# A change to a kernel

A Trainium2 kernel in raw Bass. Each change is traced through the code before it is run; then its result is given, and at the end why.

## The inputs

From the reference program:

~~~python
kernel_name = 'mk_adaln_d2_jaxref_r8_ba14d4'
~~~

The reference program's inputs, by name, type and shape:

~~~text
L0_attn_x: float32 [32, 256, 128]
L0_attn_Wq: float32 [128, 128]
L0_attn_Wk: float32 [128, 128]
L0_attn_Wv: float32 [128, 128]
L0_attn_Wo: float32 [128, 128]
L0_attn_ln_g: float32 [128]
L0_attn_ln_b: float32 [128]
L0_attn_head_scales: float32 [8]
L0_attn_head_dirs: float32 [8, 3]
L0_ffn_gate_w: bfloat16 [32, 128]
L0_ffn_bias: float32 [32]
L0_ffn_W1: bfloat16 [32, 128, 64]
L0_ffn_W3: bfloat16 [32, 128, 64]
L0_ffn_W2: bfloat16 [32, 64, 128]
L0_ffn_sw1: bfloat16 [64, 128]
L0_ffn_sw3: bfloat16 [64, 128]
L0_ffn_sw2: bfloat16 [128, 64]
L0_c: float32 [32, 128]
L0_wmod: float32 [128, 768]
L1_attn_Wk: float32 [128, 128]
L1_attn_bk: float32 [128]
L1_attn_Wq: float32 [128, 128]
L1_attn_bq: float32 [128]
L1_attn_Wv: float32 [128, 128]
L1_attn_bv: float32 [128]
L1_attn_Wbeta: float32 [16, 128]
L1_attn_bbeta: float32 [16]
L1_attn_conv_k: float32 [128, 4]
L1_attn_conv_q: float32 [128, 4]
L1_attn_conv_v: float32 [128, 4]
L1_attn_rms_w: float32 [8]
L1_attn_Wout: float32 [128, 128]
L1_attn_bout: float32 [128]
L1_ffn_norm_scale: float32 [128]
L1_ffn_w_router: float32 [8, 128]
L1_ffn_w_up: float32 [8, 704, 128]
L1_ffn_w_down: float32 [8, 128, 352]
L1_c: float32 [32, 128]
L1_wmod: float32 [128, 768]
~~~

## The kernel

This version passes the check below. Parts that the changes do not touch are left out, as marked.

~~~python
from contextlib import ExitStack
import numpy as np
import concourse.bass as bass
from concourse import mybir
F32 = mybir.dt.float32
BF16 = mybir.dt.bfloat16
U32 = mybir.dt.uint32
ALU = mybir.AluOpType
ACT = mybir.ActivationFunctionType
AX = mybir.AxisListType
B, T, D = 32, 256, 128
N = B * T
LN_EPS = 1e-5
RMS_EPS = 1e-6
CH = 512
NCH = N // CH
BPC = CH // T
H0, DH0 = 8, 16
GROUPS, PER = 2, 4
SLOT = 32
KB = T // SLOT
NEG = -1e30
SCALE0 = 1.0 / DH0 ** 0.5
GEO_D = 3
E0, I0, K0, CAP = 32, 64, 4, 2 * 512 * 4 // 32
H1, DH1, CONV = 16, 8, 4
# ... lines 27 to 33 stand in the diff
    f = {}
    f["ident"] = np.eye(128)
    f["center"] = np.eye(128) - 1.0 / 128
    f["mean"] = np.full((128, 128), 1.0 / 128)
    half = DH0 // 2
    inv = (1.0 / np.float32(10000.0) ** (np.arange(0, DH0, 2, dtype=np.float32) / np.float32(DH0))).astype(np.float32)
    freqs = np.outer(np.arange(T, dtype=np.float32), inv).astype(np.float32).astype(np.float64)
    cos, sin = np.zeros((128, T)), np.zeros((128, T))
    for i in range(128):
        cos[i] = np.cos(freqs[:, i % half])
        sin[i] = np.sin(freqs[:, i % half]) * (-1 if i % DH0 < half else 1)
    f["rope"] = np.concatenate([cos, sin], axis=1)
# ... lines 46 to 60 left out
    for half in range(2):
        f[f"head_sum{half}"] = (h[:, None] == (m % H1)[None, :]) & (m // H1 == half)[None, :]
# ... lines 63 to 70 left out
    f["iota"] = np.broadcast_to(np.arange(TILES1, dtype=np.float64), (128, TILES1))
# ... lines 72 to 75 left out
    f["choice_row"] = 128.0 * (tile + choice * (N // 128) + 1.0).reshape(1, -1) + p[:, None]
    f = {k: np.ascontiguousarray(v, dtype=np.float32) for k, v in f.items()}
    b = {}
    b["spread_bf"] = (p % (2 * SLOT) < SLOT)[:, None] & (slot[:, None] == slot[None, :])
    late = slot[:, None] < np.arange(2 * SLOT)[None, :]
    own, none = np.where(late, NEG, 0.0), np.zeros((128, SLOT))
    b["mask_pair"] = np.concatenate([own, none, own[:, 0:SLOT]], axis=1)
    b["mask_turned"] = np.tile(np.where(slot[:, None] > np.arange(SLOT)[None, :], NEG, 0.0), (1, 2))
    b = {k: np.ascontiguousarray(v, dtype=np.float32) for k, v in b.items()}
# ... lines 85 to 96 left out
class Scope(ExitStack):
# ... lines 98 to 101 left out
    def sb(self, name, shape, dt=F32):
        return self.enter_context(self.nc.sbuf_tensor(f"{self.name}_{name}", shape, dt))
    def ps(self, name, shape=(128, 512), dt=F32):
        return self.enter_context(self.nc.psum_tensor(f"{self.name}_{name}", list(shape), dt))
    def sems(self, names, tag=""):
        made = {n: self.nc.alloc_semaphore(f"{self.name}_{n}{tag}") for n in names.split()}
        self.taken += made.values()
        return Named(made)
# ... lines 110 to 113 left out
    def block(self, drain=True):
        while Scope.retired:
            self.nc.clear_and_free_semaphores(Scope.retired.pop())
        return self.enter_context(self.nc.Block(no_gpsimd_drain=not drain))
# ... lines 118 to 122 left out
def refine_roots(nc, dve, y, t, v, made, at):
    if at:
        dve.wait_ge(made, at)
    nc.vector.scalar_tensor_tensor(t, y, Rstd.CUBE, y, ALU.mult, ALU.mult).then_inc(made, 1)
    dve.wait_ge(made, at + 1)
    nc.vector.tensor_tensor(t, t, v, ALU.mult).then_inc(made, 1)
    dve.wait_ge(made, at + 2)
    nc.vector.scalar_tensor_tensor(t, t, -1.25 / Rstd.CUBE, t, ALU.add, ALU.mult).then_inc(made, 1)
    dve.wait_ge(made, at + 3)
    nc.vector.scalar_tensor_tensor(y, t, 1.875, y, ALU.add, ALU.mult).then_inc(made, 1)
    dve.wait_ge(made, at + 4)
    nc.vector.scalar_tensor_tensor(t, y, -0.5, y, ALU.mult, ALU.mult).then_inc(made, 1)
    dve.wait_ge(made, at + 5)
    nc.vector.tensor_tensor(t, t, v, ALU.mult).then_inc(made, 1)
    dve.wait_ge(made, at + 6)
    nc.vector.scalar_tensor_tensor(y, t, 1.5, y, ALU.add, ALU.mult).then_inc(made, 1)
# ... lines 139 to 142 left out
def load_phase(nc, dram, g):
# ... lines 144 to 146 left out
    with Scope(nc, "load") as s:
        rows = s.sb("rows", [128, 4, PAR, TILES, D])
# ... lines 149 to 169 left out
        c = s.sems("ln_in stats moments v guess newton shift c_in wmod0_in wmod1_in tables_in tables_bf_in silu_done"
                   " mod_done mod_read abs_done sign_done sign_scaled mod_ready")
        k = [s.sems("rows_in0 rows_in1 rows_in2 rows_in3 unit by_channel modulated by_token unit2 by_channel2 xn x_turned passed", par) for par in range(PAR)]
        block = s.block()
        x_rows = dram["x"].rearrange("b t c -> (b t) c")
        cols = lambda i, par: bass.ds(i * (PAR * CH) + par * CH, CH)
        both = range(PAR)
# ... lines 177 to 258 left out
        def _(act):
            def modulate(i):
                for par in both:
# ... lines 262 to 265 left out
                    for j in range(BPC):
                        b = batch(i, par, j)
                        last = nc.scalar.activation(h[:, i % 3, par, j * T:(j + 1) * T], channel[par][:, j * T:(j + 1) * T],
                                                    ACT.Identity, scale=g.mod[:, 0, 1, bass.ds(b, 1)],
# ... lines 270 to 300 left out
        def _(dve):
# ... lines 302 to 346 left out
            def modulation(layer):
# ... lines 348 to 350 left out
                for part in range(2):
                    nc.vector.tensor_scalar(g.mod[:, layer, 3 * part + 1, :], g.mod[:, layer, 3 * part + 1, :],
                                            1.0, None, ALU.add)
                    gate = g.mod[:, layer, 3 * part + 2, :]
# ... lines 355 to 402 left out
WIDE = tuple(T - SLOT * n for n in range(KB))
# ... lines 404 to 407 left out
PAIRS, HALF = PER // 2, 2 * SLOT
PAIR_OFF = [SLOT * (2 * (n // 2) * (n // 2 + 1) + n % 2 * (2 * (n // 2) + 2)) for n in range(KB + 1)]
def attention_phase(nc, dram, g):
    with Scope(nc, "attn") as s:
# ... lines 412 to 430 left out
        turned = s.sb("turned", [128, GROUPS, KB * T])
# ... lines 432 to 440 left out
        k = s.sems("w_in cleared signed ones share_ready qk_made v_made rows_made crossed sines straight qk_ready q_diag v_turned"
# ... lines 442 to 444 left out
        by_unit = [s.sems("made max_read exped", n) for n in range(NU + 1)]
# ... lines 446 to 449 left out
        both = range(GROUPS)
# ... lines 451 to 466 left out
        def _(pe):
# ... lines 468 to 487 left out
            def scores(b, par, u):
# ... lines 489 to 493 left out
                for n, c, size in odd:
                    for gr, side, rows, out in quarters:
                        two = S[out, gr, c - size:c + size].rearrange("p (n j) -> p n j", n=2)
                        nc.tensor.matmul(two[:, :, size - 2 * SLOT:size], g.t("spread_bf")[rows, out],
                                         g.t("mask_pair")[rows, :].rearrange("p (n j) -> p n j", n=2),
                                         start=n == odd[0][0], stop=False, skip_group_check=True,
                                         tile_position=(HALF * gr, HALF * side))
                for n, c, size in UNITS[u]:
                    for gr, side, rows, out in quarters:
                        seen = SLOT * (n + 1) if n in TRIMMED else size
                        last = nc.tensor.matmul(S[out, gr, c:c + seen], q_diag[rows, par, n, of_side[side]], kk[rows, par, 0:seen],
                                                start=False, stop=n == UNITS[u][-1][0], skip_group_check=True,
                                                tile_position=(HALF * gr, HALF * side))
                last.then_inc(by_unit[u].made, 1)
            def geo(b, par, u, parts):
# ... lines 509 to 514 left out
                for group in (starts[0:2], starts[2:]):
                    apart = group[1] - group[0] if len(group) == 2 else SLOT
                    for gr, side, rows, out in quarters:
                        if group:
                            own = S[out, gr, group[0]:group[0] + len(group) * apart].rearrange("p (n j) -> p n j", n=len(group))
                            nc.tensor.matmul(own[:, :, 0:SLOT], g.t("spread_bf")[rows, out],
                                             g.t("mask_turned")[rows, 0:len(group) * SLOT].rearrange("p (n j) -> p n j", j=SLOT),
                                             start=u != C and group[0] == starts[0], stop=False, skip_group_check=True,
                                             tile_position=(HALF * gr, HALF * side))
# ... lines 524 to 528 left out
                last.then_inc(by_unit[u].made, 1)
# ... lines 530 to 581 left out
        def _(act):
            act.wait_ge(k.cleared, 3)
            def geo_exps(b, u, parts):
                S = buffer(b, u)
                act.wait_ge(by_unit[u].made, b + 1)
# ... lines 587 to 605 left out
            def gate(b):
# ... lines 607 to 627 left out
        def _(dve):
# ... lines 629 to 638 left out
            def front_moving(b, par):
# ... lines 640 to 644 left out
                if b > 1:
                    dve.wait_ge(by_unit[B_].made, b - 1)
                nc.vector.scalar_tensor_tensor(query_rows[:, par, :], q_rows_ps[:, 0:T], g.t("row_cap")[:, 0:1], run_max[:, :],
                                               ALU.min, ALU.mult).then_inc(k.moving, 1)
            def read_max(b, u):
                S = buffer(b, u)
                dve.wait_ge(by_unit[C if u == 2 else u].made, b + 1)
# ... lines 652 to 720 left out
        def _(pool):
# ... lines 722 to 741 left out
            def rotate(b, par):
# ... lines 743 to 747 left out
                if b > 1:
                    pool.wait_ge(k.rows_made, b - 1)
                    pool.wait_ge(k.q_diag, b - 1)
                    for u in (1, 2):
                        pool.wait_ge(by_unit[u].made, b - 1)
# ... lines 753 to 758 left out
            def spread_queries(b, par):
                pool.wait_ge(k.qk_ready, b + 1)
                if b > 1:
                    for u in (1, 2):
                        pool.wait_ge(by_unit[u].made, b - 1)
# ... lines 764 to 769 left out
            def spread_keys(b, par):
                pool.wait_ge(k.keys_copied, b + 1)
                if b > 1:
                    pool.wait_ge(by_unit[B_].made, b - 1)
# ... lines 774 to 808 left out
TILES = CH // 128
ROW = D + E0
def route_phase(nc, dram, g):
# ... lines 812 to 817 left out
    with Scope(nc, "route") as s:
# ... lines 819 to 822 left out
        before = s.sb("before", [128, 128], BF16)
# ... lines 824 to 833 left out
        rows = s.sb("rows", [128, 2, SIDE, ROW])
# ... lines 835 to 857 left out
        c = s.sems("w_in experts_in zeroed consts cleared zero_out centered squared var var_turned v guess newton inv unit modulated"
                   " logits turned score rows_read route mask placed counted owned slot spread off by_slot slots_added"
                   " slots_done held tail by_slot_rest")
        rows_out = [s.sems("rows_out", n).rows_out for n in range(2)]
# ... lines 862 to 868 left out
        half = lambda par: slice(par * CH, (par + 1) * CH)
# ... lines 870 to 892 left out
        def _(pe):
# ... lines 894 to 906 left out
            def score_and_turn(i):
# ... lines 908 to 914 left out
                last.then_inc(c.turned, 1)
# ... lines 916 to 962 left out
        def _(act):
# ... lines 964 to 980 left out
            def copy_rows(i):
                act.wait_ge(c.turned, i + 1)
                if i > 1:
                    act.wait_ge(rows_out[i % 2], 16 * (i // 2))
                nc.scalar.activation(rows[:, i % 2, :, 0:D], var[:, :].rearrange("p (j c) -> p j c", c=D), ACT.Copy).then_inc(c.rows_read, 1)
# ... lines 986 to 1030 left out
        def _(dve):
# ... lines 1032 to 1035 left out
            nc.vector.tensor_copy(before[:, :], g.t("before")).then_inc(c.consts, 1)
# ... lines 1037 to 1126 left out
            nc.vector.tensor_scalar(free[:, :], held[:, 0, :], -1.0, 1.0, ALU.mult, ALU.add).then_inc(c.tail, 1)
            nc.vector.scalar_tensor_tensor(held[:, 1, :], held[:, 2, :], 128.0, held[:, 1, :], ALU.mult, ALU.add)\
                .then_inc(c.tail, 1)
            dve.wait_ge(c.tail, 2)
            nc.vector.scalar_tensor_tensor(held[:, 1, :], free[:, :], g.t("past"), held[:, 1, :], ALU.mult, ALU.add)\
                .then_inc(c.tail, 1)
            dve.wait_ge(c.tail, 3)
            nc.vector.tensor_copy(g.slot_token[:, :], held[:, 1, :])
def experts_phase(nc, dram, g):
    LAST = E0 // PAR - 1
    AHEAD = 8
    with Scope(nc, "exp") as s:
# ... lines 1139 to 1142 left out
        rows = s.sb("rows", [128, E0 * ROW])
        y = s.sb("y", [128, E0 * D])
        xgT = s.sb("xgT", [128, PAR, 128])
        gate = s.sb("gate", [I0, PAR, 128])
        hid = s.sb("hid", [I0, PAR, 128])
        gate_s = s.sb("gate_s", [I0, CH])
        hid_s = s.sb("hid_s", [I0, CH])
        turned = s.ps("turned")
        up = [s.ps(f"up{n}") for n in range(2)]
        down = [s.ps(f"down{n}") for n in range(2)]
        gate_ps, val_ps, shared = s.ps("gate_ps"), s.ps("val_ps"), s.ps("shared")
        c = s.sems("sw_ready w13 w2 turned x_copied up gate hid down y up_s gate_s hid_s shared x_done added0 added1")
        gathered = [s.sems("gathered", n).gathered for n in range(LAST + 1)]
# ... lines 1156 to 1177 left out
        def _(pe):
            def turn(i):
                pe.wait_ge(gathered[i], 16 * PAR)
                pe.wait_ge(c.x_copied, i)
# ... lines 1182 to 1184 left out
                last.then_inc(c.turned, 1)
            def make_up(i):
                pe.wait_ge(c.x_copied, i + 1)
                if i > 1:
                    pe.wait_ge(c.hid, i - 1)
# ... lines 1190 to 1194 left out
                last.then_inc(c.up, 1)
            def make_down(i):
                pe.wait_ge(c.hid, i + 1)
# ... lines 1198 to 1202 left out
                last.then_inc(c.down, 1)
            def shared_up(i):
                pe.wait_ge(c.hid_s, i)
                nc.tensor.matmul(gate_ps[0:I0, :], sw[:, 0, :], g.xnT[:, chunk(i)], start=True, stop=True)
                nc.tensor.matmul(val_ps[0:I0, :], sw[:, 1, :], g.xnT[:, chunk(i)], start=True, stop=True).then_inc(c.up_s, 1)
# ... lines 1208 to 1227 left out
        def _(act):
            def copy_x(i):
                act.wait_ge(c.turned, i + 1)
                act.wait_ge(c.up, i)
                nc.scalar.activation(xgT[:, :, :].rearrange("p n t -> p (n t)"), turned[:, 0:PAR * 128], ACT.Copy).then_inc(c.x_copied, 1)
            def silu(i):
                act.wait_ge(c.up, i + 1)
                act.wait_ge(c.hid, i)
                nc.scalar.activation(gate[:, :, :].rearrange("p n t -> p (n t)"), up[i % 2][0:I0, 0:PAR * 128], ACT.Silu)\
                    .then_inc(c.gate, 1)
            def shared_silu(i):
                act.wait_ge(c.up_s, i + 1)
                act.wait_ge(c.hid_s, i)
                nc.scalar.activation(gate_s[:, :], gate_ps[0:I0, :], ACT.Silu).then_inc(c.gate_s, 1)
            nc.scalar.activation(sw2[:, :], g.sw2_bf[:, :], ACT.Copy).then_inc(c.sw_ready, 1)
            nc.scalar.activation(w2[:, :, :], g.w2_bf[:, :, :], ACT.Copy).then_inc(c.w2, 1)
# ... lines 1244 to 1251 left out
        def _(dve):
            nc.vector.tensor_copy(sw[:, :, :], g.sw_bf[:, :, :]).then_inc(c.sw_ready, 1)
            nc.vector.tensor_copy(w13[:, :, :], g.w13_bf[:, :, :]).then_inc(c.w13, 1)
            def hidden(i):
                dve.wait_ge(c.gate, i + 1)
                dve.wait_ge(c.down, i)
                nc.vector.tensor_tensor(hid[:, :, :].rearrange("p n t -> p (n t)"), gate[:, :, :].rearrange("p n t -> p (n t)"),
                                        up[i % 2][0:I0, PAR * 128:2 * PAR * 128], ALU.mult).then_inc(c.hid, 1)
            def output(i):
                dve.wait_ge(c.down, i + 1)
# ... lines 1262 to 1265 left out
            def shared_hidden(i):
                dve.wait_ge(c.gate_s, i + 1)
                dve.wait_ge(c.shared, i)
                nc.vector.tensor_tensor(hid_s[:, :], gate_s[:, :], val_ps[0:I0, :], ALU.mult).then_inc(c.hid_s, 1)
# ... lines 1270 to 1287 left out
GT = 8
def project_phase(nc, dram, g):
# ... lines 1290 to 1294 left out
    with Scope(nc, "proj") as s:
# ... lines 1296 to 1319 left out
        made = [s.ps(f"made{n}") for n in range(4)]
        sums = s.ps("sums", (128, 512))
        wide = s.ps("wide")
        c = s.sems("w_in wide zeroed picks stats moments norm_v own guess newton shift length inv_made scale_made"
                   " tap_sum v_ready")
        k = [s.sems("rows_even rows_odd summed turned x_added x_even x_odd by_token unit by_channel modulated made0 made1 made2 made3"
# ... lines 1326 to 1330 left out
        both = range(PAR)
# ... lines 1332 to 1376 left out
        def _(pe):
            def turn(i):
                for par in both:
# ... lines 1380 to 1384 left out
                    last.then_inc(k[par].turned, 1)
# ... lines 1386 to 1398 left out
            def make_k(i):
                for par in both:
# ... lines 1401 to 1403 left out
                    nc.tensor.matmul(made[par][:, :], w[:, 0, :], moving(i, par), start=True, stop=True).then_inc(k[par].made0, 1)
# ... lines 1405 to 1435 left out
            def widen(i, n):
# ... lines 1437 to 1445 left out
                for half in halves:
                    for par in both:
                        last = nc.tensor.matmul(widened(n, par)[:, half * T:(half + 1) * T], pick[group(n, par), half, :],
                                                inv[group(n, par), :], start=True, stop=True,
                                                tile_position=(group(n, par).start, 0))
# ... lines 1451 to 1556 left out
        def _(dve):
# ... lines 1558 to 1575 left out
            def add_experts(i):
                for par in both:
                    dve.wait_ge(k[par].turned, i + 1)
# ... lines 1579 to 1666 left out
        def _(pool):
# ... lines 1668 to 1705 left out
            def step(i):
                if i == -2:
                    sum_rows(0)
                    weights()
                    for half in halves:
                        nc.gpsimd.tensor_scalar(pick[:, half, :].rearrange("p (h d) -> p h d", d=DH1),
                                                g.t("by_head")[:, :, None].to_broadcast([128, HEADS, DH1]),
                                                g.t("of_half")[:, half:half + 1], None, ALU.mult).then_inc(c.picks, 1)
# ... lines 1714 to 1724 left out
def delta_phase(nc, dram, g):
    COLS = B * DH1
    HALF = B // 2
    PAIRS = T // 2
    BODY = 2 * GT
    BODIES = T // BODY
    QUAD = 4
# ... lines 1732 to 1737 left out
    with Scope(nc, "delta") as s:
# ... lines 1739 to 1750 left out
        k = s.sems("zeroed product overlap cut less pairs_ready b_in v_rows v_in k_rows q_rows scaled A m3 m3_last out_made evac")
        by_half = [s.sems("m1 u m2 W", h) for h in range(2)]
# ... lines 1753 to 1775 left out
        def late(i, n):
            return not isinstance(i, int) or n > 0
        @block.tensor
        def _(pe):
# ... lines 1780 to 1796 left out
            def outputs(quad, parity):
# ... lines 1798 to 1801 left out
                for half in range(2):
                    for j in range(4):
                        last = nc.tensor.matmul(out_ps[parity][SLOT * j:SLOT * j + SLOT, 0:QUAD * B], g.t(f"head_sum{half}"),
                                                m3[:, parity, :, 4 * half + j, :], start=half == 0, stop=half == 1,
                                                tile_position=(0, SLOT * j))
# ... lines 1807 to 1826 left out
        def _(act):
            def rates(i, group):
# ... lines 1829 to 1831 left out
                first = BODY * i + GT * group
                nc.scalar.activation(b_ps[group % 2][:, 0:GT * B].rearrange("p (t b) -> p t b", b=B),
                                     by_token(g.bT, first, GT), ACT.Copy).then_inc(k.b_in, 1)
            def rows_of_values(group):
                if group > 1:
                    act.wait_ge(k.v_in, group - 1)
                nc.scalar.activation(v_rows[:, group % 2], by_token(g.vT, GT * group, GT), ACT.Copy).then_inc(k.v_rows, 1)
            def rows_of_keys(group):
# ... lines 1840 to 1842 left out
                nc.scalar.activation(k_rows[:, group % 2], by_token(g.kT, GT * group, GT), ACT.Copy).then_inc(k.k_rows, 1)
            def rows_of_queries(group):
# ... lines 1845 to 1847 left out
                nc.scalar.activation(q_rows[:, group % 2], by_token(g.qT, GT * group, GT), ACT.Copy).then_inc(k.q_rows, 1)
# ... lines 1849 to 1858 left out
            def scale(step):
# ... lines 1860 to 1862 left out
                nc.scalar.activation(sW[:, step % RING, :], W[:, step % RING].rearrange("p d b -> p (d b)"), ACT.Copy,
                                     scale=g.t("step")[:, bass.ds(step, 1)]).then_inc(k.scaled, 1)
# ... lines 1865 to 1985 left out
        def _(pool):
# ... lines 1987 to 1993 left out
            def body(i):
                for t in range(BODY):
# ... lines 1996 to 2004 left out
                    if t % QUAD == QUAD - 1:
# ... lines 2006 to 2011 left out
                        first = t // QUAD % 2 * QUAD
# ... lines 2013 to 2016 left out
def mix_phase(nc, dram, g):
# ... lines 2018 to 2028 left out
    with Scope(nc, "mix") as s:
# ... lines 2030 to 2045 left out
        rows = s.sb("rows", [128, 2, PAR, TILES, K1, ROW1])
# ... lines 2047 to 2058 left out
        before = s.sb("before", [128, 128], BF16)
# ... lines 2060 to 2064 left out
        first = s.sb("first", [128, SIDE])
# ... lines 2066 to 2082 left out
        c = s.sems("w_in w_ready x_first x_rest up_in up_scaled down_in consts picks region filled spare_in fills_in table ids_made"
                   " heads heads_read row_sums sums_read norm_v guess newton shift stats moments narrow narrow_out"
                   " logits scored route mask placed counted owned ranked exp named slots")
        k = [s.sems("sq0 wide on out_made mixed x_added by_token unit by_channel modulated sq2 turned rows_read skipped",
                    par) for par in range(PAR)]
        sent = list(s.sems("sent0 sent1 sent2").values())
        block = s.block(drain=False)
        cols = lambda i, par: bass.ds(i * (PAR * CH) + par * CH, CH)
        both = range(PAR)
# ... lines 2092 to 2094 left out
        def _(sp):
# ... lines 2096 to 2099 left out
            sp.dma_start(g.w_up[:, :, :], dram["w_up"]).then_inc(c.up_in, 16)
            sp.dma_start(g.w_down[:, :, :], dram["w_down"].rearrange("h e p d -> h (e p) d")).then_inc(c.down_in, 16)
# ... lines 2102 to 2105 left out
            for e in range(E1):
                end = nc.sync.value_load(filled_to[0:1, e:e + 1], min_val=0, max_val=E1 * CAP1)
                sp.dma_start(g.rows1[bass.ds(end, 128), :], fill[:, e, :]).then_inc(c.fills_in, 16)
# ... lines 2109 to 2112 left out
        def _(pe):
            def sum_heads(i):
# ... lines 2115 to 2118 left out
                for par in both:
                    pe.wait_ge(k[par].sq0, i + 1)
                    for r in range(TILES):
                        first = par * TILES + r
# ... lines 2123 to 2157 left out
            def router_and_rows(i):
                if i > 0:
                    pe.wait_ge(c.counted, i)
                for par in both:
# ... lines 2162 to 2169 left out
                    last.then_inc(k[par].turned, 1)
# ... lines 2171 to 2220 left out
        def _(act):
# ... lines 2222 to 2226 left out
            def narrow(i):
# ... lines 2228 to 2231 left out
                nc.scalar.activation(inv_t[:, :], narrow_ps, ACT.Copy).then_inc(c.narrow_out, 1)
# ... lines 2233 to 2250 left out
            def modulate(i, par):
                act.wait_ge(k[par].by_channel, i + 1)
                if i > 0:
                    act.wait_ge(k[par].turned, i)
# ... lines 2255 to 2267 left out
            def copy_rows(i, par):
                if par == 0:
                    act.wait_ge(c.newton, ROOT * (i + 4))
                act.wait_ge(k[par].turned, i + 1)
# ... lines 2272 to 2283 left out
            def scale_up(n):
# ... lines 2285 to 2287 left out
                nc.scalar.activation(some, some, ACT.Copy, scale=per_channel[:, 2:3]).then_inc(c.up_scaled, 1)
# ... lines 2289 to 2317 left out
        def _(dve):
            nc.vector.tensor_copy(before[:, :], g.t("before")).then_inc(c.consts, 1)
# ... lines 2320 to 2324 left out
            def roots(run, heads, norm, rms):
                some = slice(RMS.start if rms is not None else NORM.start if norm is not None else HEAD.start,
# ... lines 2327 to 2365 left out
            def add_mixed(i):
                dve.wait_ge(c.x_first if i == 0 else c.x_rest, 16)
                for par in both:
                    dve.wait_ge(k[par].mixed, i + 1)
                    for j in range(BPC):
                        b = i * (PAR * BPC) + par * BPC + j
                        x = g.keptT[:, bass.ds(b * T, T)]
                        last = nc.vector.scalar_tensor_tensor(x, mixed[:, par, j * T:(j + 1) * T],
                                                              g.mod[:, 1, 2, bass.ds(b, 1)], x, ALU.mult, ALU.add)
# ... lines 2375 to 2385 left out
            def skip(i):
                for par in both:
                    dve.wait_ge(k[par].modulated, i + 1)
                    dve.wait_ge(k[par].by_token, i + 1)
                    for j in range(BPC):
                        b = i * (PAR * BPC) + par * BPC + j
                        x = g.keptT[:, bass.ds(b * T, T)]
                        last = nc.vector.scalar_tensor_tensor(x, h4[:, par, j * T:(j + 1) * T],
                                                              g.mod[:, 1, 5, bass.ds(b, 1)], x, ALU.mult, ALU.add)
                    last.then_inc(k[par].skipped, 1)
            def choose(i):
                then = Chain(dve, c.route, ROUTE, i)
                for par in both:
                    dve.wait_ge(k[par].turned, i + 1)
# ... lines 2400 to 2402 left out
                def first_best(scores, n):
# ... lines 2404 to 2413 left out
                    then(nc.vector.tensor_reduce(first[:, :], tied[:, :, :], AX.X, ALU.max))
                    then(nc.vector.tensor_tensor(onehot[:, :, n, :], tied[:, :, :], first[:, :, None].to_broadcast([128, SIDE, E1]),
# ... lines 2416 to 2448 left out
            def tile_table():
# ... lines 2450 to 2458 left out
                table(nc.vector.tensor_tensor(past[:, :, :], g.t("iota")[:, :, None].to_broadcast([128, TILES1, E1]),
                                              ends[:, None, :].to_broadcast([128, TILES1, E1]), ALU.is_ge))
                table(nc.vector.tensor_reduce(of_tile[:, :], past[:, :, :], AX.X, ALU.add))
                table(nc.vector.tensor_scalar(g.tile_expert[:, :], of_tile[:, :], E1 - 1.0, None, ALU.min), wait=False)
                table(nc.vector.tensor_tensor(past[:, :, :], past[:, :, :], jump[:, None, :].to_broadcast([128, TILES1, E1]), ALU.mult))
# ... lines 2464 to 2497 left out
        def _(pool):
# ... lines 2499 to 2511 left out
            def send(i):
                first = i * SIDE
                if i > 1:
                    for n, done in enumerate(sent):
                        pool.wait_ge(done, 16 * sent_by((i - 1) * SIDE * K1, n))
                nc.gpsimd.tensor_copy(rows[:, i % 2, :, :, :, D:D + 1].bitcast(U32).rearrange("p a j n w -> p (a j n) w"),
                                      ids[:, first:first + SIDE, :].rearrange("p t c -> p (t c)")[:, :, None]).then_inc(c.named, 1)
                pool.wait_ge(c.ranked, i + 1)
                nc.gpsimd.tensor_copy(slot[:, first * K1:(first + SIDE) * K1], place_of[:, :, :].rearrange("p j c -> p (j c)"))\
# ... lines 2521 to 2524 left out
                for par in both:
                    pool.wait_ge(k[par].rows_read, i + 1)
                    for j in range(TILES):
                        for n in range(K1):
                            at = (first + par * TILES + j) * K1 + n
                            if at >= FLIGHT:
                                pool.wait_ge(sent[at % FLIGHT], 16 * (at // FLIGHT))
                            nc.gpsimd.indirect_dma_start(g.rows1, bass.IndirectOffsetOnAxis(slot[:, at:at + 1], 0),
                                                         rows[:, i % 2, par, j, n, :], None).then_inc(sent[at % FLIGHT], 16)
            for i in range(0, LAST + 1):
                send(i)
            pool.wait_ge(c.up_scaled, PIECES)
# ... lines 2537 to 2558 stand in the diff
            for n in range(TILES1):
                row = nc.sync.value_load(g.tile_row[0:1, n:n + 1], min_val=0, max_val=E1 * CAP1 + (E1 - 1) * 128)
                if n >= RING:
                    sp.wait_ge(ring[n % RING].sent, 16 * (n // RING))
                sp.dma_start(xg[:, n % RING, :], g.rows1[bass.ds(row, 128), :]).then_inc(ring[n % RING].loaded, 16)
        @block.gpsimd
        def _(pool):
            for n in range(TILES1):
                pool.wait_ge(k[n % 2].y, n // 2 + 1)
                nc.gpsimd.indirect_dma_start(g.choice_rows, bass.IndirectOffsetOnAxis(xg[:, n % RING, D:D + 1].bitcast(U32), 0),
                                             y[:, n % RING, :], None).then_inc(ring[n % RING].sent, 16)
            for u in range(RING):
                pool.wait_ge(ring[u].sent, 16 * ((TILES1 - 1 - u) // RING + 1))
        @block.tensor
        def _(pe):
            def turn(n):
                par = n % 2
                pe.wait_ge(ring[n % RING].loaded, 16 * (n // RING + 1))
                if n >= 2:
                    pe.wait_ge(k[par].x_copied, n // 2)
# ... lines 2579 to 2606 stand in the diff
                if n + AHEAD < TILES1:
                    turn(n + AHEAD)
                if n < TILES1:
                    up(n)
                if n >= BEHIND:
                    down(n - BEHIND)
        @block.scalar
        def _(act):
            def copy_x(n):
                par = n % 2
                act.wait_ge(k[par].turned, n // 2 + 1)
                if n >= 4:
                    act.wait_ge(k[par].val, n // 2 - 1)
                nc.scalar.activation(xgT[:, n % 4, :], x_ps[par][:, 0:128], ACT.Copy).then_inc(k[par].x_copied, 1)
            def bring_gate(n):
# ... lines 2622 to 2628 stand in the diff
                act.wait_ge(k[par].gate, n // 2 + 1)
# ... lines 2630 to 2635 stand in the diff
            for n in range(TILES1):
                if n + AHEAD < TILES1:
                    bring_gate(n + AHEAD)
                    copy_x(n + AHEAD)
# ... lines 2640 to 2655 stand in the diff
                nc.vector.tensor_tensor(hid[:, n % 4, :], sg[:, par, :], val_ps[par][:, 0:WIDE], ALU.mult)\
                    .then_inc(k[par].hid, 1)
            def output(n):
                par = n % 2
                dve.wait_ge(k[par].down, n // 2 + 1)
                if n >= RING:
                    dve.wait_ge(ring[n % RING].sent, 16 * (n // RING))
                nc.vector.tensor_scalar(y[:, n % RING, :], y_ps[par][:, 0:D], xg[:, n % RING, D + 1:D + 2], None, ALU.mult)\
                    .then_inc(k[par].y, 1)
            for n in range(AHEAD):
                bring_val(n)
            for n in range(TILES1 + BEHIND):
                if n + AHEAD < TILES1:
                    bring_val(n + AHEAD)
                if n < TILES1:
# ... lines 2671 to 2673 left out
def combine_phase(nc, dram, g, out):
    DEEP = 4
    with Scope(nc, "comb") as s:
        rows = s.sb("rows", [128, DEEP, K1, TILES, D])
# ... lines 2678 to 2682 left out
        k = s.sems("mixed turned y back copied")
        rows_in = list(s.sems("in0 in1 in2 in3").values())
        sent = list(s.sems("out0 out1 out2 out3").values())
        block = s.block()
        out_rows = out.rearrange("b t c -> (b t) c")
        chunk = lambda c, first=0: bass.ds(first + c * CH, CH)
# ... lines 2689 to 2697 left out
        def _(pe):
            def turn(c):
# ... lines 2700 to 2704 left out
                last.then_inc(k.turned, 1)
# ... lines 2706 to 2719 left out
        def _(act):
            for c in range(NCH):
# ... lines 2722 to 2724 left out
                nc.scalar.activation(done[:, c % DEEP].rearrange("p r c -> p (r c)"), by_row[c % 2][:, :], ACT.Copy).then_inc(k.copied, 1)
# ... lines 2726 to 2730 left out
        def _(dve):
            def add(c):
                dve.wait_ge(rows_in[c % DEEP], 32 * (c // DEEP + 1))
                if c > 1:
                    dve.wait_ge(k.turned, c - 1)
                nc.vector.tensor_tensor(mixed[:, c % 2], rows[:, c % DEEP, 0], rows[:, c % DEEP, 1], ALU.add).then_inc(k.mixed, 1)
            def gate(c):
                dve.wait_ge(k.turned, c + 1)
                if c > 1:
                    dve.wait_ge(k.back, c - 1)
                for j in range(BPC):
                    b = c * BPC + j
                    here = lambda ap: ap.rearrange("c (r p) -> c r p", r=TILES)[:, :, j * 128 // BPC:(j + 1) * 128 // BPC]
                    last = nc.vector.scalar_tensor_tensor(here(y[:, c % 2, :]), here(by_channel[c % 2][:, :]),
                                                          g.mod[:, 1, 5, bass.ds(b, 1)],
                                                          g.keptT[:, bass.ds(b * T, T)].rearrange("c (p r) -> c r p", r=TILES),
                                                          ALU.mult, ALU.add)
                last.then_inc(k.y, 1)
            for c in range(NCH + 1):
                if c < NCH:
                    add(c)
                if c > 0:
                    gate(c - 1)
def launch_arrays(inputs):
# ... lines 2755 to 2757 left out
    out["tables"] = np.concatenate(list(f.values()), 1)
    out["tables_bf"] = np.concatenate(list(bf.values()), 1)
# ... lines 2760 to 2763 left out
    out["ln"] = np.stack([a["L0_attn_ln_g"], a["L0_attn_ln_b"]], 1)
    def packed(w):
        return w.reshape((GROUPS, PER, DH0) + w.shape[1:]).swapaxes(0, 1).reshape(w.shape)
    wq, wk, wv = (a[f"L0_attn_W{n}"] for n in "qkv")
    out["w_attn"] = np.stack([w.T for w in (wq, wk, packed(wv))], 1)
    to_head = np.arange(H0).reshape(GROUPS, PAIRS, 2).swapaxes(1, 2)
    out["wo"] = a["L0_attn_Wo"].T.reshape(H0, DH0, D)[to_head.reshape(-1)].reshape(D, D)
    dirs = np.zeros((H0, DH0, 2, GROUPS, HALF), np.float32)
# ... lines 2772 to 2777 left out
    out["dirs"] = dirs.reshape(128, 2, 128)
    out["hs"] = np.repeat(a["L0_attn_head_scales"][to_head].reshape(2 * GROUPS, 1, PAIRS), SLOT, 1).reshape(D, PAIRS)
    out["gate_w"] = a["L0_ffn_gate_w"].T
    out["gate_bias"] = a["L0_ffn_bias"][None, :]
    out["sw13"] = np.stack([a["L0_ffn_sw1"].T, a["L0_ffn_sw3"].T], 1)
    out["sw2"] = a["L0_ffn_sw2"].T
    out["w13"] = np.concatenate([a["L0_ffn_W1"], a["L0_ffn_W3"]], 2).transpose(1, 0, 2)
    out["w2"] = a["L0_ffn_W2"].transpose(1, 0, 2)
    out["w1_qkv"] = np.stack([a[f"L1_attn_W{n}"].T for n in "kqv"], 1)
    out["w_beta"] = a["L1_attn_Wbeta"].T
    out["b1"] = np.stack([a[f"L1_attn_b{n}"] for n in "kqv"] + [np.repeat(a["L1_attn_bbeta"], DH1)], 1)
    out["taps"] = np.stack([a[f"L1_attn_conv_{n}"] for n in "kqv"], 1)
    out["v_taps"] = a["L1_attn_conv_v"].T.reshape(1, -1)
    at = np.arange(D)
    channel = DH1 * (at % H1) + 4 * (at // H1 % 2) + at // SLOT
# ... lines 2793 to 2802 stand in the diff
    cols, nf = table_columns(f)
    cols_bf, nb = table_columns(bf)
    with ExitStack() as ctx:
        g = Shared()
        g.tab = ctx.enter_context(nc.sbuf_tensor("tables_sb", [128, nf], F32))
        g.tab_bf = ctx.enter_context(nc.sbuf_tensor("tables_bf_sb", [128, nb], BF16))
        def t(name):
            if name in cols:
                return g.tab[:, cols[name][0]:cols[name][1]]
            return g.tab_bf[:, cols_bf[name][0]:cols_bf[name][1]]
        g.t = t
        g.mod = ctx.enter_context(nc.sbuf_tensor("mod", [128, 2, 6, B], F32))
        g.xT = ctx.enter_context(nc.sbuf_tensor("xT", [128, N], F32))
        g.xnT = ctx.enter_context(nc.sbuf_tensor("xnT", [128, N], F32))
        g.slot_token = ctx.enter_context(nc.sbuf_tensor("slot_token", [128, E0], U32))
        g.rows = nc.dram_tensor("rows", (N + CAP, ROW), F32, kind="Internal").ap()
# ... lines 2819 to 2822 left out
        first_experts = ctx.enter_context(ExitStack())
        held = lambda name, shape: first_experts.enter_context(nc.sbuf_tensor(name, shape, BF16))
        g.w13_bf, g.w2_bf = held("w13_bf", [128, E0, 2 * I0]), held("w2_bf", [I0, E0, D])
        g.sw_bf, g.sw2_bf = held("sw_bf", [128, 2, I0]), held("sw2_bf", [I0, D])
        route_phase(nc, dram, g)
        experts_phase(nc, dram, g)
        first_experts.close()
        g.kT, g.vT = g.xT, g.xnT
        rates = ctx.enter_context(ExitStack())
        g.qT = rates.enter_context(nc.sbuf_tensor("qT", [128, N], F32))
        g.bT = rates.enter_context(nc.sbuf_tensor("bT", [128, N], F32))
        project_phase(nc, dram, g)
        delta_phase(nc, dram, g)
# ... lines 2836 to 2842 stand in the diff
        g.choice_rows = nc.dram_tensor("choice_rows", (K1 * N + 2 * E1 * 128, D), F32, kind="Internal").ap()
        mix_phase(nc, dram, g)
        ffn_phase(nc, dram, g)
        combine_phase(nc, dram, g, out)
        while Scope.retired:
            nc.clear_and_free_semaphores(Scope.retired.pop())
        nc.all_engine_barrier()
def kernel(**inputs):
    import concourse.bacc as bacc
    from concourse.bass_utils import run_bass_kernel_spmd
# ... lines 2853 to 2859 left out
~~~

## The check

Each version is built for the chip and then run in the instruction-level simulator with its race detector on. The run must end, and the outputs must be finite and agree with the reference within bounds. A version can fail by a data race, a semaphore race, a deadlock, NaN or inf, wrong values, a read of memory that it has not written, or a refusal by the build. The simulator fills memory that was never written with NaN and refuses most reads of bytes that still belong to an earlier tile. The race detector takes semaphore waits and drains, with what follows from them, as order. Queue order serves between TensorE's matmuls and transposes, except in the row-tile case below; on another engine it does not order a compute instruction's write after an earlier compute instruction's read, whatever the distance. It also counts as data races, when nothing orders them, two engines on one PSUM bank and 32-partition quadrant, reads included; two matmuls from different row tiles of one tiling mode into one bank and quadrant; and two Pool instructions in which different Q7 cores both read or both write the same 16 partitions, the cores being counted from each operand's start partition. A wait on an engine's compute instruction covers its earlier compute instructions. Most reads of SBUF or PSUM bytes last written under another tensor's name are refused, padding included.

## Change 1, to the kernel above

~~~diff
--- before.py
+++ after.py
@@ -27,7 +27,8 @@
 E1, HID, K1 = 8, 352, 2
 TILES1 = K1 * N // 128 + E1 - 1
 CAP1, ROW1 = N + 128, 128 + 4
-HC = [(0, 128), (128, 128), (256, 96)]
+MAIN, SPLIT = 256, 320
+DOWN = 4
 def constants():
     p = np.arange(128)
     quad, slot = p // SLOT, p % SLOT
@@ -2537,22 +2538,26 @@
             for n, done in enumerate(sent):
                 pool.wait_ge(done, 16 * sent_by((LAST + 1) * SIDE * K1, n))
 def ffn_phase(nc, dram, g):
-    P = len(HC)
     RING = 16
     AHEAD = 2
     BEHIND = 2
-    WIDE = P * 128
+    WIDE = MAIN + 128
+    GATE = HID + 96
     with Scope(nc, "ffn") as s:
         xg = s.sb("xg", [128, RING, ROW1])
         y = s.sb("y", [128, RING, D])
-        w_up = s.sb("w_up", [128, 4, 2, WIDE])
+        w_up = s.sb("w_up", [128, 4, 2 * HID])
         xgT = s.sb("xgT", [128, 4, 128])
         sg = s.sb("sg", [128, 2, WIDE])
         hid = s.sb("hid", [128, 4, WIDE])
         x_ps, val_ps, gate_ps, y_ps = ([s.ps(f"{n}{par}") for par in range(2)] for n in ("x", "val", "gate", "y"))
         ring = [s.sems("loaded sent", n) for n in range(RING)]
         padded = s.sems("padded").padded
-        k = [s.sems("w_val w_gate turned x_copied gate val sg hid down y", par) for par in range(2)]
+        k = [s.sems("w_val w_gate turned x_copied gate val sg tail hid down y", par) for par in range(2)]
+        late = slice(MAIN, WIDE)
+        wide_tail = (slice(64, 128), slice(0, 64))
+        tail_from = (slice(0, 32), slice(64, 96))
+        tail_to = (slice(32, 64), slice(96, 128))
         block = s.block(drain=False)
         @block.sync
         def _(sp):
@@ -2579,28 +2584,50 @@
                 nc.tensor.transpose(x_ps[par][:, 0:128], xg[:, n % RING, 0:D], g.t("ident")).then_inc(k[par].turned, 1)
             def up(n):
                 par = n % 2
+                w, x = w_up[:, n % 4, :], xgT[:, n % 4, :]
                 pe.wait_ge(k[par].x_copied, n // 2 + 1)
-                for half, brought, out, made, read in ((1, k[par].w_gate, gate_ps[par], k[par].gate, k[par].sg),
-                                                       (0, k[par].w_val, val_ps[par], k[par].val, k[par].hid)):
-                    pe.wait_ge(brought, n // 2 + 1)
-                    if n >= 2:
-                        pe.wait_ge(read, n // 2)
-                    for p in range(P):
-                        last = nc.tensor.matmul(out[:, 128 * p:128 * p + 128], w_up[:, n % 4, half, 128 * p:128 * p + 128],
-                                                xgT[:, n % 4, :], start=True, stop=True)
-                    last.then_inc(made, 1)
+                pe.wait_ge(k[par].w_gate, n // 2 + 1)
+                pe.wait_ge(k[par].w_val, n // 2 + 1)
+                if n >= 2:
+                    pe.wait_ge(k[par].tail, n // 2)
+                for p in range(2):
+                    nc.tensor.matmul(gate_ps[par][:, 128 * p:128 * p + 128], w[:, GATE + 128 * p:GATE + 128 * p + 128], x,
+                                     start=True, stop=True)
+                if par == 0:
+                    last = nc.tensor.matmul(gate_ps[par][:, late], w[:, SPLIT:GATE], x, start=True, stop=True)
+                else:
+                    nc.tensor.matmul(gate_ps[par][0:64, late], w[:, SPLIT + 64:GATE], x, start=True, stop=True, tile_position=(0, 0))
+                    last = nc.tensor.matmul(gate_ps[par][64:128, late], w[:, SPLIT:SPLIT + 64], x, start=True, stop=True,
+                                            tile_position=(0, 64))
+                last.then_inc(k[par].gate, 1)
+                if n >= 2:
+                    pe.wait_ge(k[par].hid, n // 2)
+                for p in range(2):
+                    last = nc.tensor.matmul(val_ps[par][:, 128 * p:128 * p + 128], w[:, 128 * p:128 * p + 128], x, start=True, stop=True)
+                if par == 0:
+                    if n + 1 < TILES1:
+                        pe.wait_ge(k[1].x_copied, n // 2 + 1)
+                        pe.wait_ge(k[1].w_val, n // 2 + 1)
+                        if n >= 2:
+                            pe.wait_ge(k[1].hid, n // 2)
+                        nc.tensor.matmul(val_ps[1][wide_tail[1], late], w_up[:, (n + 1) % 4, MAIN:SPLIT], xgT[:, (n + 1) % 4, :],
+                                         start=True, stop=True, tile_position=(0, 0))
+                    last = nc.tensor.matmul(val_ps[0][wide_tail[0], late], w[:, MAIN:SPLIT], x, start=True, stop=True,
+                                            tile_position=(0, 64))
+                last.then_inc(k[par].val, 1)
             def down(n):
                 par = n % 2
                 e = nc.tensor.value_load(g.tile_expert[0:1, n:n + 1], min_val=0, max_val=E1 - 1)
                 pe.wait_ge(k[par].hid, n // 2 + 1)
                 if n >= 2:
                     pe.wait_ge(k[par].y, n // 2)
-                for p in range(P):
+                for p in range(3):
                     last = nc.tensor.matmul(y_ps[par][:, 0:D], hid[:, n % 4, 128 * p:128 * p + 128],
-                                            g.w_down[:, bass.ds(e * P + p, 1), :].rearrange("h o d -> h (o d)"),
-                                            start=p == 0, stop=p == P - 1)
+                                            g.w_down[:, bass.ds(e * DOWN + (p if p < 2 else 2 + par), 1), :]
+                                            .rearrange("h o d -> h (o d)"),
+                                            start=p == 0, stop=p == 2)
                 last.then_inc(k[par].down, 1)
-            pe.wait_ge(padded, 1)
+            pe.wait_ge(padded, 2)
             for n in range(AHEAD):
                 turn(n)
             for n in range(TILES1 + BEHIND):
@@ -2622,7 +2649,7 @@
                 e = nc.scalar.value_load(g.tile_expert[0:1, n:n + 1], min_val=0, max_val=E1 - 1)
                 if n >= 4:
                     act.wait_ge(k[n % 2].gate, n // 2 - 1)
-                nc.scalar.activation(w_up[:, n % 4, 1, 0:HID], g.w_up[:, bass.ds(e * 2 + 1, 1), :].rearrange("c o h -> c (o h)"),
+                nc.scalar.activation(w_up[:, n % 4, HID:2 * HID], g.w_up[:, bass.ds(e * 2 + 1, 1), :].rearrange("c o h -> c (o h)"),
                                      ACT.Copy).then_inc(k[n % 2].w_gate, 1)
             def silu(n):
                 par = n % 2
@@ -2630,6 +2657,9 @@
                 if n >= 2:
                     act.wait_ge(k[par].hid, n // 2)
                 nc.scalar.activation(sg[:, par, :], gate_ps[par][:, 0:WIDE], ACT.Silu).then_inc(k[par].sg, 1)
+                nc.scalar.activation(val_ps[par][tail_to[par], late], gate_ps[par][tail_from[par], late], ACT.Copy)\
+                    .then_inc(k[par].tail, 1)
+            act.wait_ge(padded, 2)
             for n in range(AHEAD):
                 bring_gate(n)
                 copy_x(n)
@@ -2640,16 +2670,18 @@
                 silu(n)
         @block.vector
         def _(dve):
-            nc.vector.memset(w_up[:, :, :, HID:WIDE], 0.0).then_inc(padded, 1)
+            for par in range(2):
+                nc.vector.memset(val_ps[par][tail_from[par], late], 0.0).then_inc(padded, 1)
             def bring_val(n):
                 e = nc.vector.value_load(g.tile_expert[0:1, n:n + 1], min_val=0, max_val=E1 - 1)
                 if n >= 4:
                     dve.wait_ge(k[n % 2].val, n // 2 - 1)
-                nc.vector.tensor_copy(w_up[:, n % 4, 0, 0:HID], g.w_up[:, bass.ds(e * 2, 1), :].rearrange("c o h -> c (o h)"))\
+                nc.vector.tensor_copy(w_up[:, n % 4, 0:HID], g.w_up[:, bass.ds(e * 2, 1), :].rearrange("c o h -> c (o h)"))\
                     .then_inc(k[n % 2].w_val, 1)
             def hidden(n):
                 par = n % 2
                 dve.wait_ge(k[par].sg, n // 2 + 1)
+                dve.wait_ge(k[par].tail, n // 2 + 1)
                 dve.wait_ge(k[par].val, n // 2 + 1)
                 if n >= 4:
                     dve.wait_ge(k[par].down, n // 2 - 1)
@@ -2793,10 +2825,15 @@
     out["w1_out"] = a["L1_attn_Wout"].T[channel]
     out["cols1"] = np.stack([np.tile(a["L1_attn_rms_w"], H1)[channel], a["L1_attn_bout"], a["L1_ffn_norm_scale"]], 1)
     out["router"] = a["L1_ffn_w_router"].T
-    out["w_up"] = a["L1_ffn_w_up"].reshape(E1 * 2, HID, D).transpose(2, 0, 1)
-    down = np.zeros((E1, len(HC) * 128, D), np.float32)
-    down[:, :HID] = a["L1_ffn_w_down"].transpose(0, 2, 1)
-    out["w_down"] = down.reshape(E1, len(HC), 128, D).transpose(2, 0, 1, 3)
+    up = a["L1_ffn_w_up"].reshape(E1, 2, HID, D)
+    gate = np.concatenate([up[:, 1, SPLIT:], up[:, 1, MAIN:SPLIT], up[:, 1, :MAIN]], 1)
+    out["w_up"] = np.stack([up[:, 0], gate], 1).reshape(E1 * 2, HID, D).transpose(2, 0, 1)
+    rows = a["L1_ffn_w_down"].transpose(0, 2, 1)
+    down = np.zeros((E1, DOWN, 128, D), np.float32)
+    down[:, 0], down[:, 1] = rows[:, 0:128], rows[:, 128:MAIN]
+    for par, (first, second) in enumerate(((64, 32), (0, 96))):
+        down[:, 2 + par, first:first + 64], down[:, 2 + par, second:second + 32] = rows[:, MAIN:SPLIT], rows[:, SPLIT:]
+    out["w_down"] = down.transpose(2, 0, 1, 3)
     return {k: np.ascontiguousarray(v) for k, v in out.items()}
 def build(nc, dram, out):
     f, bf = constants()
@@ -2836,7 +2873,7 @@
         rates.close()
         g.keptT = g.xT
         g.w_up = ctx.enter_context(nc.sbuf_tensor("w_up_sb", [128, E1 * 2, HID], F32))
-        g.w_down = ctx.enter_context(nc.sbuf_tensor("w_down_sb", [128, E1 * len(HC), D], F32))
+        g.w_down = ctx.enter_context(nc.sbuf_tensor("w_down_sb", [128, E1 * DOWN, D], F32))
         g.tile_row = ctx.enter_context(nc.sbuf_tensor("tile_row", [128, TILES1], mybir.dt.int32))
         g.tile_expert = ctx.enter_context(nc.sbuf_tensor("tile_expert", [128, TILES1], mybir.dt.int32))
         g.rows1 = nc.dram_tensor("rows1", (E1 * CAP1 + E1 * 128, ROW1), F32, kind="Internal").ap()
~~~

### Trace

1. The diff in order.
 - Constants: `HC` becomes `MAIN, SPLIT = 256, 320` and `DOWN = 4`.
 - `ffn_phase` setup: `WIDE` stays 384; `GATE = HID + 96 = 448`; `w_up` shrinks to [128, 4, 704]; new semaphore `tail`; slices `late` (256:384), `wide_tail`, `tail_from`, `tail_to`.
 - `up`: one gate group, then one val group. Even tiles also compute the next odd tile's 64-row val tail.
 - `down`: index `e*4 + (p or 2+par)`; `padded` is awaited at 2.
 - Scalar: gate goes to columns 352:704; after silu, a copy from gate PSUM to val PSUM; a wait on `padded`.
 - Vector: memsets of val PSUM replace the w_up padding memset; `hidden` also waits on `tail`.
 - Host packing of `w_up` and `w_down`; SBUF `g.w_down` has 32 rows instead of 24.

2. Column layout. `w_up[:, slot]` holds val rows 0:352 at 0:352, then gate permuted: rows 320:352 at 352:384, rows 256:320 at 384:448, rows 0:256 at 448:704. Main gate matmuls read 448+128p, ending at 704, in bounds. The even late matmul reads `w[:, 320:448]`: val 320:352, gate 320:352, gate 256:320. Output partitions are therefore 0:32 val tail, 32:64 gate tail, 64:128 gate 256:320. Odd: partitions 0:64 take `w[:, 384:448]`, gate 256:320; partitions 64:128 take `w[:, 320:384]`, val tail at 64:96 and gate tail at 96:128. All widths match.

3. Are val and gate paired? Even: val_ps partitions 64:128 receive val 256:320 (`wide_tail[0]`), and 32:64 receive the copy of gate_ps 0:32, val 320:352. sg at 64:128 is silu of gate 256:320 and at 32:64 silu of gate 320:352. Pairing holds. sg 0:32 is silu of val, multiplied by val_ps 0:32, memset zero. Odd: val_ps[1] partitions 0:64 take val 256:320, 96:128 take val 320:352 from 64:96, and 64:96 is zero. Pairing holds. `w_down`: par 0 puts rows 256:320 at 64 and 320:352 at 32; par 1 at 0 and 96. Both match, and the other rows are zero. Host `down` has shape (E1, 4, 128, D), transposed (2,0,1,3), fitting the DMA rearrange `h e p d -> h (e p) d` into 32 rows.

4. Do the memset zeros survive? Val matmuls write [0:128, 0:256] and late columns only in `wide_tail`. A start flag clears bits, not data, as the Trainium skill's PSUM page states, and these matmuls are single groups. So the data at `tail_from` persists. The tail copy is a ScalarE write to quadrants 1 or 3. The bits for the val main columns are irrelevant since nothing accumulates. Zeros hold.

5. PSUM bank and quadrant conflicts on val_ps. Writers are PE (columns 0:256 all quadrants, then wide_tail), ACT's tail copy (tail_to quadrant), and DVE in `hidden`. Tail copy for tile n follows `silu(n)`, which waits on gate n. PE then proceeds to val(n) main matmuls, on all four quadrants of bank val_ps[par]. Does anything order the ACT tail write to val_ps[par], quadrant 1 or 3, against those matmuls? Before val, the printed PE waits are only `k[par].hid >= n//2`, the previous tile of that parity. Take n=0: PE issues the gate, increments `gate` to 1, then immediately issues `val_ps[0][:, 0:128]` on all quadrants. ACT, on `gate` = 1, runs the silu of gate_ps[0], then the copy into val_ps[0][32:64, 256:384].

6. Is there a wait closing this? ACT `silu` shows `act.wait_ge(k[par].gate, n // 2 + 1)`, then the `hid` wait only for n >= 2, value n//2. Neither mentions `val`. PE's `tail` wait in `up(n)` is n//2, for the previous tile of that parity. So val(n) matmuls and tail(n) are not ordered in either direction. Could ACT reach `val` indirectly? `bring_gate(n + AHEAD)` precedes `silu(n)` and at n+2 >= 4 waits `gate`, n//2; `copy_x(n+2)` waits `val >= (n+2)//2 - 1 = n//2`, the earlier tile of the parity, and `turned >= (n+2)//2 + 1`.

7. Does that `turned` wait order it? The PE loop calls `turn(n + AHEAD)` before `up(n)`, so transpose n+2 comes before gate(n) and val(n). Covering `turned` says nothing about val(n). On PE, `tail` for n is first awaited in up(n+2). At n=0 the PE streams gate, val main, and the odd tail in one run; ACT's silu and copy start at the gate's completion. The memory is disjoint in bytes: columns 256:384 against 0:256. The bank and quadrant are the same: [128, 512] fp32 is one 2 KiB bank, and partitions 32:64 form quadrant 1, written by both engines.

8. The Trainium skill's PSUM page says two engines touching one bank × 32-partition quadrant collide even at disjoint columns, a TensorE write against a ScalarE write among them. The check counts it as a data race. For n=0 this pair, PE val_ps[0][:, 0:128] against ACT val_ps[0][32:64, 256:384], is unordered on every schedule, since no semaphore chain connects them.

9. The odd tile is examined too. In up(0), PE writes val_ps[1][0:64, late], quadrants 0 and 1; tail(1) writes quadrant 3 after gate(1), and gate(1) follows up(0) on PE, so that pair is ordered. But val_ps[1][:, 0:128] in up(1) comes after gate(1) and covers quadrant 3, so tail(1) is again unordered with it.

10. Other places. Row tiles: tile_position (0,0) and (0,64) with 128-row contraction are column tiles, disjoint quadrants, legal. The matmul stationary of 64 columns fits outputs of 64 partitions. Gate_ps reuse: up(n) waits `tail >= n//2`, which covers silu as ACT's earlier instruction, so gate_ps is free. DVE `hidden` reads val after `tail` and `val`, ordered. The ACT copy reads gate_ps after silu on the same engine, both reads. Its input starts at partition 0 or 64 and its output at 32 or 96, 32 partitions each.

11. Weight reuse: `bring_val(n+2)` at n=2 waits `val`, tile 0's group, but the even late gate matmul of that tile also reads val columns 320:352 of the slot; it precedes val on PE, hence covered. For odd n, the slot's val columns MAIN:SPLIT are read in up(n-1), earlier still. `bring_gate` waits on `gate`, which covers the late matmul reading 320:448. No deadlock appears: up(0) waits x_copied and w_val of tile 1, both produced by the AHEAD = 2 prologue.

12. Memset ordering: PE and ACT both wait `padded` 2, so those writes are ordered. SBUF growth: w_down adds 8 × 512 B = 4 KiB, w_up drops from 12288 to 11264 B; small growth, total not formable.

13. The values are consistent, so the layout by itself would produce correct output. The deciding fault is the tail copy into val_ps[par] with no order against the same tile's val main matmuls in the same bank and quadrant. It arises from the first tile, on every schedule. The forecast is a data race by PSUM bank conflict.

Verdict before the run: it fails with a data race (chance of passing: 5 in 100).

### Result

The version failed with a data race.

~~~text
PsumBankConflict: PSUM bank conflict (core 0): Activation WRITE(ffn_val0) and the earlier PE WRITE(ffn_val0) both use PSUM bank 2, partitions 32-63, and nothing orders them: the earlier instruction is PE instruction #8674 and engine Activation is only synchronized with PE instructions through #8672.
Prior Instruction I-29055 :  PE Matmult out=[dt.float32@ffn_val0_set+128:[[512, 128], [1, 128]]] in=[dt.float32@ffn_xgT_set:[[512, 128], [1, 128]], dt.float32@ffn_w_up_set+128:[[2816, 128], [1, 128]]] start_tensor_calc=True stop_tensor_calc=True tile_size=(128, 128) tile_position=(0, 0) 
Current Instruction I-36391 : ACT Activation out=[dt.float32@ffn_val0_set+16640:[[512, 32], [1, 128]]] in=[dt.float32@ffn_gate0_set+256:[[512, 32], [1, 128]], 0, 1, 0] func=ActivationFunctionType.Copy  update:S[ffn_tail0]++1
~~~

## Trying a fix

Steps 5 to 8 found this. PE #8674 writes `ffn_val0` columns 128:256; offset 16640 is partition 32, column 256, the `tail_to[0]` copy. Activation's #8672 belongs to the gate group. Waiting on `val` immediately before the copy supplies order for both parities, step 9 included, while `silu` still overlaps.

~~~diff
--- before.py
+++ after.py
@@ -2658,4 +2658,5 @@
                     act.wait_ge(k[par].hid, n // 2)
                 nc.scalar.activation(sg[:, par, :], gate_ps[par][:, 0:WIDE], ACT.Silu).then_inc(k[par].sg, 1)
+                act.wait_ge(k[par].val, n // 2 + 1)
                 nc.scalar.activation(val_ps[par][tail_to[par], late], gate_ps[par][tail_from[par], late], ACT.Copy)\
                     .then_inc(k[par].tail, 1)
~~~

The last val matmul increments `val`, so the copy follows every PE write to its bank for that tile; `hid` already orders the reuse. The new risk is a deadlock: an even val group needs the next tile's `x_copied` and `w_val`, yet both are issued before this `silu`, and its `hid` wait names an earlier tile. The next `val` increment waits for this `tail`. Some risk remains in unprinted lines or a fault hidden behind the first. Chance of passing: 88 in 100.

The patched version passed the check.

The run confirms that the one added wait clears the reported pair and that no deadlock or second fault follows in the check; the patched version was not run on a chip. The wait cures the fault. It gives up the copy's overlap with the same tile's val group.

The forecast's "both are issued before this `silu`" is false for `w_val`: Vector issues `bring_val`, and nothing orders it before ACT's `silu`. It still cannot deadlock: `bring_val(n + 1)` itself waits only on tile n-3's `val`, and the loop issues it in iteration n-1, so any `hidden` or `output` ahead of it in Vector's queue belongs to tile n-2 or earlier. The calls in that loop's left-out lines are taken to follow the same order.

## Why change 1 failed

The rule is in the check's text and the Trainium skill's PSUM page: a TensorE write and a ScalarE write into one bank and quadrant need an order even where their bytes are disjoint. An overlap raises `PSUM_COLLISION` and can drop the ScalarE write. A chip would be harmed whenever the two overlap; how often they would was not measured.

In the passing kernel only PE wrote the val PSUM and only Vector read it, so ACT needed no wait on this tile's val matmuls.

The trace in hindsight. The forecast was right. Step 5 decided it, with steps 6 to 8 closing the other waits.

Step 5's "the printed PE waits are only `k[par].hid >= n//2`" is false: `x_copied`, `w_gate`, `w_val` and, for n >= 2, `tail` precede it in `up`; between gate and the main val matmuls `hid` stands alone, and only for n >= 2.

Step 5 also counts "DVE in `hidden`" among the writers of val_ps, which is false: `hidden` reads `val_ps` and writes `hid`; DVE's only writes there are the two memsets.

Step 7's "in one run" is false for the odd tail: `k[1].x_copied` and `k[1].w_val` are awaited before it, though after both main matmuls.

The failing run reported the even pair. It did not report the odd pair of step 9; the same added wait orders it, and the patched version passed with both parities run.

To carry over. When a change lets one engine read or write part of a PSUM bank and quadrant that another engine also uses, find what orders each such pair of accesses, in either direction, other columns included; a wait on a semaphore signalled by an earlier matmul group does not cover a later one.
